# A change to a kernel

A Trainium2 kernel in raw Bass. Each change is traced through the code before it is run; then its result is given, and at the end why.

## The inputs

The reference program's inputs, by name, type and shape:

~~~text
L0_attn_hidden_states: float32 [16, 1024, 256]
L0_attn_in_proj_w: float32 [1024, 256]
L0_attn_conv_w: float32 [512, 1, 4]
L0_attn_conv_b: float32 [512]
L0_attn_x_proj_w: float32 [192, 128]
L0_attn_dt_proj_w: float32 [512, 16]
L0_attn_dt_proj_b: float32 [512]
L0_attn_A_log: float32 [512, 16]
L0_attn_Dskip: float32 [512]
L0_attn_out_proj_w: float32 [256, 512]
L0_ffn_w_gate: float32 [704, 256]
L0_ffn_w_up: float32 [704, 256]
L0_ffn_w_down: float32 [256, 704]
~~~

## The kernel

This version passes the check below. Parts that the changes do not touch are left out, as marked.

~~~python
from contextlib import ExitStack
import concourse.bass as bass
from concourse import mybir
F32 = mybir.dt.float32
BF16 = mybir.dt.bfloat16
U32 = mybir.dt.uint32
ALU = mybir.AluOpType
ACT = mybir.ActivationFunctionType
AX = mybir.AxisListType.X
P = 128
BATCH, SEQ, DM = 16, 1024, 256
HEADS, NST, RANK, TAPS = 4, 16, 16, 4
DI = HEADS * P
KM = DM // P
INNER = 704
HALF = INNER // 2
KI = -(-INNER // P)
PADI = KI * P
CH = 512
UNITS = BATCH * SEQ // CH * HEADS
TILES = BATCH * SEQ // P
STEPS = UNITS * NST
PER = SEQ // CH * HEADS
TRIP = PER * NST
BLK = 16
WROWS = 88
WCH = INNER // WROWS
EPS = 1e-5
EPS_COL = DM * (EPS * DM) ** 0.5
SCALE_MIN = 1e-12
POWER = 2.0 ** 22
EXP_BITS = 0x7F800000
ROUNDER = 1.5 * 2.0 ** 22
TIE = 2.0 ** -24 / 1.375
# ... lines 35 to 41 stand in the diff
ON_DVE = [g for g in range(STEPS) if g % NST not in BY_POOL]
ON_POOL = [g for g in range(STEPS) if g % NST in BY_POOL]
def of_dve(g):
    return g // NST * N_DVE + sum(n not in BY_POOL for n in range(g % NST))
def of_pool(g):
    return g // NST * N_POOL + sum(n in BY_POOL for n in range(g % NST))
# ... lines 48 to 51 left out
Q = P // 2
START = {"norm": 6, "pre": 2, "scan": 0, "post": -4}
COUNT = {"norm": TILES, "pre": UNITS, "scan": UNITS, "post": TILES}
LEAD, TRAIL = 8, 8
HALF_ST = NST // 2
def early_chunk(u):
    return u.mod(PER) < HEADS
def carry_count(u, half):
    return 2 * (u.val() // PER * HEADS + u.mod(HEADS)) + half + 1
class Ix:
# ... lines 62 to 65 left out
    def val(self, times=1, plus=0):
        return self.b * (self.per * times) + (self.k * times + plus)
    def mod(self, m):
        assert self.per % m == 0
        return self.k % m
    def div(self, m, times=1, plus=0):
        assert self.per % m == 0
        return self.b * (self.per // m * times) + (self.k // m * times + plus)
    def within(self, count):
        return not isinstance(self.b, int) or 0 <= self.val() < count
def wait(eng, sem, value):
    if isinstance(value, int) and value <= 0:
        return
    eng.wait_ge(sem, value)
# ... lines 80 to 86 left out
def build(nc, hidden, win_t, conv_w, conv_b, xw, dtw, dt_b, a_log, dskip, wo_t, w_gate, w_up, w_down,
# ... lines 88 to 90 left out
    with ExitStack() as ctx:
        def sb(name, shape, dt=F32):
            return ctx.enter_context(nc.sbuf_tensor(name, [P] + shape, dt))
        def bank(name):
            return ctx.enter_context(nc.psum_tensor(name, [P, 512], F32))
        def sem(name):
            return ctx.enter_context(nc.semaphore(name))
        ident = sb("ident", [P])
        swap = sb("swap", [P])
        sel = sb("sel", [NST, P], BF16)
        less = sb("less", [2, P], BF16)
        minus_half = sb("minus_half", [2])
        win = sb("win", [KM, 2 * DI])
# ... lines 104 to 109 stand in the diff
        aneg = sb("aneg", [HEADS, NST])
        dsk = sb("dsk", [HEADS])
        wo = sb("wo", [HEADS, DM])
        wg = sb("wg", [KM, INNER])
        wu = sb("wu", [KM, INNER])
        wd = sb("wd", [KI, DM])
        state = sb("state", [NST, CH])
        carry = sb("carry", [HEADS, NST])
        decay = sb("decay", [RING, CH])
        cs = sb("cs", [C_RING, 2, CH])
        brow = sb("brow", [WEIGHED_ROWS, CH])
        prod = sb("prod", [P_RING, 2, CH])
        delta = sb("delta", [2, CH])
        du = sb("du", [2, CH])
        uu = sb("uu", [4, CH])
        sz = sb("sz", [4, CH])
        pieces = sb("pieces", [2, CH], BF16)
        yg = sb("yg", [2, HEADS, CH])
        xearly = sb("xearly", [TAPS - 1 + CH])
        xlate = sb("xlate", [TAPS - 1 + CH])
        ycross = xlate[:, TAPS - 1:]
        halo = sb("halo", [HEADS, TAPS - 1])
        xdbl = sb("xdbl", [CH])
        hi = sb("hi", [CH], BF16)
        mid = sb("mid", [CH], BF16)
        xin = sb("xin", [2, DM + 1])
        sum1 = sb("sum1", [1])
        ve = sb("ve", [2, 2])
        xn = sb("xn", [2, DM + 1])
        xnt = sb("xnt", [2, KM, CH])
        xres = sb("xres", [2, DM])
        x1 = sb("x1", [4, DM])
        sum2 = sb("sum2", [1])
        v2_eps = sb("v2_eps", [DM + 1])
        v2 = v2_eps[:, 0:DM]
        vs = sb("vs", [3, DM // BLK])
# ... lines 146 to 148 left out
        hv = [hh[:, i, 0:INNER] for i in range(2)]
        hs = sb("hs", [3, INNER // BLK])
        hw = sb("hw", [HALF])
        ht = sb("ht", [KI, P])
        ot = sb("ot", [2, DM])
        db = [bank(f"db{i}") for i in range(3)]
        ybank = bank("ybank")
        pbank = bank("pbank")
# ... lines 157 to 162 stand in the diff
        zeroed = sem("zeroed")
        a_exp = sem("a_exp")
        a_ready = sem("a_ready")
        quantised = [sem(f"quantised_{w}") for w in ("gate", "up", "down")]
# ... lines 167 to 180 left out
        scanned = sem("scanned")
        weighted = sem("weighted")
        summed = sem("summed")
        cross_taken = sem("cross_taken")
# ... lines 185 to 191 stand in the diff
        conv_mm = sem("conv_mm")
        sz_done = sem("sz_done")
        u_done = sem("u_done")
        xd_mm = sem("xd_mm")
# ... lines 196 to 215 left out
        v_scale = sem("v_scale")
# ... lines 217 to 224 left out
        h_op = sem("h_op")
        h_scale = sem("h_scale")
# ... lines 227 to 234 left out
        c_rows = nc.dram_tensor("c_rows", (2, NST, CH), F32, kind="Internal").ap()
        b_rows = nc.dram_tensor("b_rows", (2, NST, CH), F32, kind="Internal").ap()
        block = ctx.enter_context(nc.Block())
        stage = [state[:, 4 * i:4 * i + 4, :].rearrange("p a b -> p (a b)") for i in range(4)]
        early = yg[:, :, :, :].rearrange("p a h c -> p (a h c)")
        W_GATE, W_UP, W_DOWN = range(3)
        GU_COLS, D_COLS = WCH * DM, KM * INNER
        w_raw = [stage[0][0:WROWS, 0:GU_COLS], stage[1][0:WROWS, 0:GU_COLS], early[:, 0:D_COLS]]
        w_tmp = [stage[2][0:WROWS, 0:GU_COLS], stage[3][0:WROWS, 0:GU_COLS], early[:, D_COLS:2 * D_COLS]]
        w_scale = [prod[0:rows, :, :].rearrange("p r t c -> p (r t) c")[:, w, 0:3 * P].rearrange("p (a b) -> p a b", a=3)[:, :, 0:cols // BLK]
                   for w, (rows, cols) in enumerate(((WROWS, GU_COLS), (WROWS, GU_COLS), (P, D_COLS)))]
# ... lines 246 to 249 left out
        def trips(eng, unit, behind=None):
            for j in range(-LEAD, PER):
# ... lines 252 to 254 left out
            for b in range(1, BATCH - 1):
                for j in range(PER):
                    unit(b, j)
            for j in range(PER + TRAIL):
                unit(BATCH - 1, j)
        def timetable(b, j, n):
            u = Ix(b, j, PER)
            def due(job, slot):
                if n != slot % NST:
                    return None
                o = u + (START[job] - slot // NST)
                return o if o.within(COUNT[job]) else None
            return u, due
        def blocks(ap):
            return ap.rearrange("p (n k) -> p n k", k=BLK)
        def spread(ap, n):
            return ap.unsqueeze(2).broadcast_to([ap.shape[0], n, BLK])
        @block.sync
        def _(sp):
            def const(dst, src):
                sp.dma_start(dst, src).then_inc(ld_const, 16)
            def constants(j):
# ... lines 277 to 286 left out
                const(dsk[:, :], dskip)
                const(sel[:, :, :], sel_c[:, 0:NST, :])
                const(wo[:, :, :], wo_t.rearrange("(h p) n -> p h n", p=P))
            sp.dma_start(ident[:, :], ident_c).then_inc(ld_ident, 16)
            def spread_c(u, p):
# ... lines 292 to 295 left out
                rows = c_rows[u.mod(2), 2 * p:2 * p + 2, :].rearrange("n c -> (n c)")
                sp.dma_start(cs[:, i % C_RING, :, :].rearrange("p n c -> p (n c)"),
                             rows.unsqueeze(0).broadcast_to([P, 2 * CH])).then_inc(c_landed[i % C_RING], 16)
            def copy_b(u, n):
                g = u.val(NST, n)
                i = of_pool(g)
                if n == BY_POOL[0]:
                    sp.wait_ge(b_written, u.val(16, 16))
                if i >= WEIGHED_ROWS:
                    wait(sp, scanned, ON_POOL[i - WEIGHED_ROWS] + 1)
                row = b_rows[u.mod(2), n:n + 1, :]
                sp.dma_start(brow[:, i % WEIGHED_ROWS, :], row.broadcast_to([P, CH])).then_inc(b_landed[i % WEIGHED_ROWS], 16)
            def step(b, j, n):
                u, due = timetable(b, j, n)
                if v := due("pre", 18):
# ... lines 311 to 325 left out
                if w := due("scan", 11):
                    spread_c(w, 7)
                if w := due("scan", -3):
# ... lines 329 to 341 stand in the diff
                    sp.dma_start(xres[:, t.mod(2), :], x_tiles[t.val()]).then_inc(ld_res[t.mod(2)], 16)
                if t := due("norm", -17):
                    wait(sp, var1_done, t.val(plus=-1))
                    wait(sp, var2_done, t.val(plus=-12))
                    sp.dma_start(xin[:, t.mod(2), 0:DM], x_tiles[t.val()]).then_inc(ld_x[t.mod(2)], 16)
# ... lines 347 to 354 left out
            for s in ot_free:
                sp.wait_ge(s, 16 + 16 * TILES // 2)
        CONSTS = 11 * 16
        @block.scalar
        def _(act):
            act.preload_act_table_set("exp_and_others")
            act.wait_ge(zeroed, 6)
            for w, dram in ((W_GATE, w_gate), (W_UP, w_up), (W_DOWN, w_down)):
                rows = w_raw[w].shape[0]
                act.dma_start(w_raw[w].rearrange("p (c k) -> p c k", k=dram.shape[1]),
                              dram.rearrange("(c p) k -> p c k", p=rows)).then_inc(ld_weight[w], 16)
            def decay_of(w, n):
                g = w.val(NST, n)
                if n == 0:
                    act.wait_ge(delta_done, w.val(plus=1))
                if n in BY_POOL:
                    wait(act, scanned, g + 1 - DB_BANKS)
                    out, done = db[g % DB_BANKS][:, :], decayed_psum
                else:
                    i = of_dve(g)
                    if i >= RING:
                        wait(act, scanned, ON_DVE[i - RING] + 1)
                    out, done = decay[:, i % RING, :], decayed
                act.activation(out, delta[:, w.mod(2), :], ACT.Exp,
                               scale=aneg[:, w.mod(HEADS), n:n + 1]).then_inc(done, 1)
            def keep_carry(w, half):
                if early_chunk(w):
                    rows = slice(half * HALF_ST, (half + 1) * HALF_ST)
                    wait(act, scanned, w.val(NST, (half + 1) * HALF_ST))
                    act.activation(carry[:, w.mod(HEADS), rows], state[:, rows, CH - 1],
                                   ACT.Copy).then_inc(carried, 1)
            def silu_gate(t, part):
# ... lines 387 to 390 left out
                act.activation(hv[t.mod(2)][:, part * HALF:(part + 1) * HALF], bank_a[:, 0:HALF],
                               ACT.Silu).then_inc(silu_g, 1)
            def fetch_h(t, part):
# ... lines 394 to 396 left out
                act.activation(ht[:, 3 * part:3 * part + 3, :],
                               bank_b[:, 0:3 * P].rearrange("p (k t) -> p k t", k=3),
                               ACT.Copy).then_inc(ht_done, 1)
            def step(b, j, n):
                u, due = timetable(b, j, n)
                if t := due("norm", 19):
                    act.wait_ge(xn_tp, t.val(plus=1))
                    wait(act, z_mm, t.div(4, 4, -4))
                    i = t.mod(4)
                    act.activation(xnt[:, t.mod(8) // 4, :, i * P:(i + 1) * P],
                                   bank_b[:, 0:DM].rearrange("p (k t) -> p k t", k=KM),
                                   ACT.Copy).then_inc(xnt_done, 1)
                if t := due("post", 54):
                    act.wait_ge(h_round, t.val(4, 2))
# ... lines 411 to 420 stand in the diff
                    decay_of(w, 0)
                if w := due("scan", -4):
# ... lines 423 to 438 stand in the diff
                    decay_of(w, 12)
                if w := due("scan", 8):
                    decay_of(w, 14)
                if w := due("scan", 9):
                    decay_of(w, 15)
                if v := due("pre", 17):
                    act.wait_ge(res_mm, v.val(2, 1))
                    act.activation(mid[:, :], pbank[:, :], ACT.Copy).then_inc(mid_done, 1)
# ... lines 447 to 450 left out
                if t := due("norm", -3):
                    act.wait_ge(ld_x[t.mod(2)], t.div(2, 16, 16))
                    wait(act, centred1, t.val())
                    x = xin[:, t.mod(2), 0:DM]
                    act.activation(x, x, ACT.Copy, accum_out=sum1[:, :]).then_inc(sum1_done, 1)
                if t := due("norm", -2):
                    act.wait_ge(sum1_done, t.val(plus=1))
                    wait(act, xn_tp, t.val(plus=-1))
                    act.activation(xn[:, t.mod(2), 0:DM], xin[:, t.mod(2), 0:DM], ACT.Identity, bias=sum1[:, 0:1],
                                   scale=-float(DM)).then_inc(centred1, 1)
                if t := due("norm", -1):
                    act.wait_ge(centred1, t.val(plus=1))
                    wait(act, rstd_done, t.val())
                    act.activation(xin[:, t.mod(2), :], xn[:, t.mod(2), :], ACT.Square, scale=DM ** -0.5,
                                   accum_out=ve[:, 0, 0:1]).then_inc(var1_done, 1)
                if t := due("norm", 14):
                    act.wait_ge(rstd_done, t.val(plus=1))
                    act.activation(xn[:, t.mod(2), 0:DM], xn[:, t.mod(2), 0:DM], ACT.Copy,
# ... lines 469 to 474 left out
                if t := due("post", 18):
                    act.wait_ge(sum2_done, t.val(plus=1))
                    wait(act, v_tp, t.val())
                    act.activation(v2, x1[:, t.mod(4), :], ACT.Identity, bias=sum2[:, 0:1],
                                   scale=-float(DM)).then_inc(centred2, 1)
                if t := due("post", 19):
# ... lines 481 to 483 left out
                    act.activation(xin[:, (t.val() + 1) % 2, :], v2_eps[:, :], ACT.Square, scale=DM ** -0.5,
                                   accum_out=ve[:, 1, 0:1]).then_inc(var2_done, 1)
                if t := due("post", 20):
                    act.wait_ge(rstd_done, t.val(plus=12))
                    act.activation(v2, v2, ACT.Copy, scale=ve[:, 1, 1:2]).then_inc(v_done, 1)
                if w := due("scan", 20):
# ... lines 490 to 492 left out
                    act.activation(ycross, cross[:, :], ACT.Copy).then_inc(cross_taken, 1)
# ... lines 494 to 501 left out
                if t := due("post", 24):
                    act.wait_ge(v_norm, t.val(plus=1))
                    wait(act, h_op, t.val(2))
                    act.activation(bank_b[:, 0:DM], v2, ACT.Abs, scale=POWER).then_inc(v_abs, 1)
                if t := due("post", 52):
# ... lines 507 to 509 left out
                    act.activation(cross[:, 0:HALF], hv[t.mod(2)][:, 0:HALF], ACT.Abs, scale=POWER).then_inc(h_abs, 1)
                if v := due("pre", 8):
# ... lines 512 to 515 left out
                    if v.mod(PER) < HEADS:
                        act.activation(xearly[:, TAPS - 1:], pbank[:, :], ACT.Copy).then_inc(x_evac, 1)
                        act.activation(halo[:, h, :], pbank[:, CH - TAPS + 1:], ACT.Copy).then_inc(x_evac, 1)
                    else:
                        wait(act, x_evac, v.val(2, -6))
                        act.activation(xlate[:, 0:TAPS - 1], halo[:, h, :], ACT.Copy).then_inc(x_evac, 1)
                        act.activation(xlate[:, TAPS - 1:], pbank[:, :], ACT.Copy).then_inc(x_evac, 1)
                if v := due("pre", 12):
                    act.preload_act_table_set("silu_and_others")
                    h = v.mod(HEADS)
                    act.wait_ge(conv_mm, v.val(plus=1))
                    wait(act, y_taken, v.val(plus=-3))
                    wait(act, du_done, v.val(plus=-3))
# ... lines 529 to 535 stand in the diff
                    act.wait_ge(v_tp, t.val(plus=1))
                    wait(act, gu_mm, t.val(4))
                    act.activation(vt[:, :, :], bank_b[:, 0:DM].rearrange("p (k t) -> p k t", k=KM),
                                   ACT.Copy).then_inc(vt_done, 1)
                if v := due("pre", 15):
# ... lines 541 to 545 left out
                    act.activation(hi[:, :], pbank[:, :], ACT.Copy).then_inc(xd_evac, 1)
                    act.activation(xdbl[:, :], pbank[:, :], ACT.Copy).then_inc(xd_evac, 1)
                if v := due("pre", 19):
                    act.wait_ge(res_mm, v.val(2, 2))
                    wait(act, b_spread, v.val(N_DVE, -N_DVE))
                    act.activation(pieces[:, v.mod(2), :], pbank[:, :], ACT.Copy).then_inc(pieces_done, 1)
                if due("post", 37) and not due("pre", 21):
                    act.preload_act_table_set("exp_and_others")
                if v := due("pre", 21):
# ... lines 555 to 558 left out
                    act.activation(delta[:, v.mod(2), :], pbank[:, :], ACT.Softplus,
# ... lines 560 to 564 left out
            def place(w):
                if w == W_DOWN:
                    act.wait_ge(zeroed, 1)
                    for k in range(KI):
                        rows = min(P, INNER - k * P)
                        act.wait_ge(wt_pe, 2 * KM + k + 1)
                        act.activation(wd[0:rows, k, :], (bank_a, bank_b)[k % 2][0:rows, 0:DM],
                                       ACT.Copy, scale=-1.0).then_inc(wt_act, 1)
                else:
                    dst, by = ((wg, 1.0), (wu, 1.0))[w]
                    for k in range(KM):
                        act.wait_ge(wt_pe, w * KM + k + 1)
                        act.activation(dst[:, k, 0:HALF], bank_a[:, 0:HALF], ACT.Copy, scale=by).then_inc(wt_act, 1)
                        act.activation(dst[:, k, HALF:INNER], bank_b[:, 0:HALF], ACT.Copy,
                                       scale=by).then_inc(wt_act, 1)
            def place_weight(j):
                if j == -4:
# ... lines 582 to 588 stand in the diff
        @block.gpsimd
        def _(pool):
            pool.memset(wd[:, :, :], 0.0).then_inc(zeroed, 1)
            pool.memset(xearly[:, 0:TAPS - 1], 0.0).then_inc(zeroed, 1)
            pool.memset(xn[:, :, DM:DM + 1], EPS_COL).then_inc(zeroed, 1)
            pool.memset(v2_eps[:, DM:DM + 1], EPS_COL).then_inc(zeroed, 1)
            pool.memset(minus_half[:, :], -0.5).then_inc(zeroed, 1)
            pool.memset(hh[:, :, :], 0.0).then_inc(zeroed, 1)
            for i in range(2):
                pool.memset(ot[:, i, :], 0.0).then_inc(ot_free[i], 16)
            pool.wait_ge(zeroed, 6)
            def rstd(t1, t2):
                if t1:
                    pool.wait_ge(var1_done, t1.val(plus=1))
                    wait(pool, xn_done, t1.val())
                if t2:
                    pool.wait_ge(var2_done, t2.val(plus=1))
                    wait(pool, v_done, t2.val())
                which = slice(0 if t1 else 1, 2 if t2 else 1)
                pool.tensor_tensor(ve[:, which, 1], ve[:, which, 0], minus_half[:, which],
                                   ALU.pow).then_inc(rstd_done, 1)
            def drive(w, n):
                g = w.val(NST, n)
                i = of_pool(g)
                s = i % WEIGHED_ROWS
                wait(pool, b_landed[s], 16 * (i // WEIGHED_ROWS + 1))
                pool.wait_ge(du_done, w.val(plus=1))
                pool.tensor_tensor(brow[:, s, :], brow[:, s, :], du[:, w.mod(2), :], ALU.mult).then_inc(db_pool, 1)
            def weigh(w, p):
# ... lines 618 to 622 left out
                pool.tensor_tensor(prod[:, r, :, :], state[:, 2 * p:2 * p + 2, :], cs[:, c, :, :],
                                   ALU.mult).then_inc(weighted, 1)
            def step(b, j, n):
# ... lines 626 to 642 left out
                if t := due("post", 22):
                    pool.wait_ge(v_scale, t.val(3, 3))
                    pool.tensor_tensor(blocks(v2), blocks(v2), spread(vs[:, 2, :], DM // BLK),
                                       ALU.mult).then_inc(v_norm, 1)
                if t := due("post", 26):
# ... lines 648 to 658 stand in the diff
                    wait(pool, db_done, v.val(N_DVE, -N_DVE))
                    wait(pool, db_pool, v.val(N_POOL, -N_POOL))
                    pool.tensor_tensor(du[:, v.mod(2), :], delta[:, v.mod(2), :], uu[:, v.mod(4), :],
                                       ALU.mult).then_inc(du_done, 1)
# ... lines 663 to 675 stand in the diff
                    hb = blocks(hv[t.mod(2)])
                    pool.tensor_tensor(hb, hb, spread(hs[:, 2, :], INNER // BLK),
                                       ALU.mult).then_inc(h_norm, 1)
                if t := due("post", 57):
                    pool.wait_ge(h_round, t.val(4, 4))
                    hb = blocks(hv[t.mod(2)])
                    pool.tensor_tensor(hb, hb, spread(hs[:, 1, :], INNER // BLK),
                                       ALU.mult).then_inc(h_quant, 1)
            def quantise(w, k):
                pool.wait_ge(quantised[w], k)
                s = w_scale[w]
                pool.tensor_tensor(blocks(w_raw[w]), blocks(w_raw[w]),
                                   spread(s[:, 2 if k == 3 else 1, :], s.shape[2]), ALU.mult).then_inc(quantised[w], 1)
# ... lines 689 to 693 left out
            def free_stage(j):
                if j == -1:
                    pool.wait_ge(quantised[W_DOWN], 10)
                if j == 0:
                    pool.wait_ge(wt_pe, 2 * KM + KI)
# ... lines 699 to 708 stand in the diff
                return dve.tensor_scalar(w.bitcast(U32), x.bitcast(U32), EXP_BITS, None, ALU.bitwise_and)
            def round_magic(x, w):
                return dve.tensor_scalar(w, w, 1.0, ROUNDER, ALU.max, ALU.mult)
            def round_up(x, w):
                return dve.tensor_tensor(x, x, w, ALU.add)
            def round_down(x, w):
                return dve.tensor_tensor(x, x, w, ALU.subtract)
            ROUND = (round_bits, round_magic, round_up, round_down)
            def quantise(w, k):
# ... lines 718 to 728 stand in the diff
                    dve.scalar_tensor_tensor(raw, raw, -TIE, raw, ALU.mult, ALU.add).then_inc(quantised[w], 1)
                if k >= 5:
                    ROUND[k - 5](raw, tmp).then_inc(quantised[w], 1)
            def round_up_h(t, part):
                dve.wait_ge(h_abs, t.val(2, part + 1))
                step_up(cross, HALF, hv[t.mod(2)][:, part * HALF:(part + 1) * HALF]).then_inc(h_round, 1)
# ... lines 735 to 743 stand in the diff
                    gated(t, 1)
# ... lines 745 to 751 stand in the diff
                if t := due("post", 25):
                    dve.wait_ge(v_abs, t.val(plus=1))
                    wait(dve, h_round, (t + -2).val(4, 4))
                    step_up(bank_b, DM, v2).then_inc(v_round, 1)
# ... lines 756 to 762 stand in the diff
                if t := due("post", 54):
                    round_up_h(t, 0)
                if t := due("post", 55):
                    round_up_h(t, 1)
            def magnitude(o, n):
                return o[:, 0:n].bitcast(BF16).rearrange("p (n h) -> p n h", h=2)[:, :, 1]
            def step_up(o, n, x):
                return dve.scalar_tensor_tensor(hw[:, 0:n], magnitude(o, n), ROUNDER, x, ALU.max, ALU.add)
            def step_down(o, n, x):
                return dve.scalar_tensor_tensor(x, magnitude(o, n), ROUNDER, hw[:, 0:n], ALU.max, ALU.subtract)
            def gated(t, part):
                hp = hv[t.mod(2)][:, part * HALF:(part + 1) * HALF]
                dve.wait_ge(gu_mm, t.val(4, 2 * part + 2))
                dve.wait_ge(silu_g, t.val(2, part + 1))
                dve.tensor_tensor(hp, hp, bank_b[:, 0:HALF], ALU.mult).then_inc(h_op, 1)
            def round_down_h(t, part):
                dve.wait_ge(h_round, t.val(4, 2 * part + 1))
                step_down(cross, HALF, hv[t.mod(2)][:, part * HALF:(part + 1) * HALF]).then_inc(h_round, 1)
            def behind(b, j, n, due):
                if t := due("post", 16):
                    dve.wait_ge(op_mm, t.val(plus=1))
                    dve.wait_ge(ld_res[t.mod(2)], t.div(2, 16, 16))
                    dve.tensor_tensor(x1[:, t.mod(4), :], bank_a[:, 0:DM], xres[:, t.mod(2), :],
                                      ALU.add).then_inc(x1_done, 1)
                if t := due("post", 73):
                    dve.wait_ge(dn_mm, t.val(plus=1))
                    dve.wait_ge(ot_free[t.mod(2)], t.div(2, 16, 16))
                    dve.tensor_tensor(ot[:, t.mod(2), :], bank_a[:, 0:DM], x1[:, t.mod(4), :],
# ... lines 791 to 803 stand in the diff
                    round_down_h(t, 1)
            def step(b, j, n):
                u, due = timetable(b, j, n)
                g1 = Ix(b, j * NST + n + 1, TRIP)
                if g1.within(STEPS) and g1.val() % NST not in BY_POOL:
# ... lines 809 to 813 left out
                    dve.tensor_tensor(t[:, :], t[:, :], du[:, gu % 2, :], ALU.mult).then_inc(db_done, 1)
                between(b, j, n, due)
                g = Ix(b, j * NST + n, TRIP)
                if g.within(STEPS):
                    h = u.mod(HEADS)
                    late = u.mod(PER) >= HEADS
                    bank_g = db[g.val() % DB_BANKS][:, :]
                    if n in BY_POOL:
# ... lines 822 to 834 left out
                    dve.tensor_tensor_scan(state[:, n, :], by, plus, start, ALU.mult, ALU.add).then_inc(scanned, 1)
# ... lines 836 to 841 left out
            def constants(j):
                if j == -4:
                    dve.wait_ge(a_exp, 1)
                    dve.tensor_scalar(aneg[:, :, :], aneg[:, :, :], -1.0, None, ALU.mult).then_inc(a_ready, 1)
                    dve.wait_ge(ld_const, CONSTS)
                    dve.tensor_scalar(win[:, :, :], win[:, :, :], -1.0, None, ALU.mult).then_inc(a_ready, 1)
                    dve.wait_ge(ld_ident, 16)
                    dve.tensor_copy(swap[:, 0:Q], ident[:, Q:P]).then_inc(a_ready, 1)
                    dve.tensor_copy(swap[:, Q:P], ident[:, 0:Q]).then_inc(a_ready, 1)
                    for h in range(HEADS):
# ... lines 852 to 857 stand in the diff
            trips(dve, unit, constants)
        @block.tensor
        def _(pe):
            pe.wait_ge(ld_ident, 16)
            pe.wait_ge(zeroed, 6)
            def step(b, j, n):
                u, due = timetable(b, j, n)
                side(b, u, due)
            def spread_b(g):
                gu, gn = g // NST, g % NST
                if gn == 0:
                    wait(pe, pieces_done, gu + 1)
                wait(pe, scanned, g + 1 - DB_BANKS)
                pe.matmul(db[g % DB_BANKS][:, :], sel[:, gn, :], pieces[:, gu % 2, :],
                          start=True, stop=True).then_inc(b_spread, 1)
            def sum_up(w, pairs):
                for p in pairs:
                    if p == 0:
                        wait(pe, y_taken, w.val())
# ... lines 877 to 879 left out
                    for k in range(2):
                        for r in range(2):
                            rows = slice(r * Q, (r + 1) * Q)
                            c = r ^ k
                            last = pe.matmul((ybank, cross)[k][c * Q:(c + 1) * Q, :], ident[rows, rows],
# ... lines 885 to 896 stand in the diff
                if part == 1:
                    pe.wait_ge(h_op, t.val(2, 1))
                elif (t + 11).within(TILES):
# ... lines 900 to 902 left out
                for k in range(KM):
                    last = pe.matmul(bank_b[:, 0:HALF], vt[:, k, :], wu[:, k, part * HALF:(part + 1) * HALF],
                                     start=(k == 0), stop=(k == KM - 1))
                last.then_inc(gu_mm, 1)
            def turn_h(t, part):
# ... lines 908 to 915 left out
                for k in range(3):
                    last = pe.transpose(bank_b[:, k * P:(k + 1) * P],
                                        hh[:, t.mod(2), (3 * part + k) * P:(3 * part + k + 1) * P],
                                        ident[:, :])
                last.then_inc(h_tp, 1)
            def gate(t, part, ks):
                for k in ks:
# ... lines 923 to 932 left out
                    last = pe.matmul(bank_a[:, 0:HALF], vt[:, k, :], wg[:, k, part * HALF:(part + 1) * HALF],
                                     start=(k == 0), stop=(k == KM - 1))
                if k == KM - 1:
                    last.then_inc(gu_mm, 1)
            def down(t, ks):
                for k in ks:
# ... lines 939 to 945 left out
                    last = pe.matmul(bank_a[:, 0:DM], ht[:, k, :], wd[:, k, :],
                                     start=(k == 0), stop=(k == KI - 1))
                if k == KI - 1:
                    last.then_inc(dn_mm, 1)
# ... lines 950 to 956 stand in the diff
                        wait(pe, o_done, t.val(plus=-3))
                for h in heads:
                    last = pe.matmul(bank_a[:, 0:DM], yg[:, t.mod(8) // 4, h, i * P:(i + 1) * P],
                                     wo[:, h, :], start=(h == 0), stop=(h == HEADS - 1))
                if h == HEADS - 1:
                    last.then_inc(op_mm, 1)
            def side(b, u, due):
                peeled = isinstance(b, int)
                def in_proj(v, part, k):
                    h = v.mod(HEADS)
                    return pe.matmul((pbank, bank_a)[part][:, :], win[:, k, part * DI + h * P:part * DI + (h + 1) * P],
                                     xnt[:, v.mod(8) // 4, k, :], start=(k == 0), stop=(k == KM - 1))
                if w := due("scan", -2):
                    spread_b(w.val(NST, 0))
                if w := due("scan", 0):
# ... lines 972 to 987 stand in the diff
                    spread_b(w.val(NST, 12))
                if w := due("scan", 12):
                    spread_b(w.val(NST, 14))
                if w := due("scan", 13):
                    spread_b(w.val(NST, 15))
# ... lines 993 to 1004 left out
                if v := due("pre", 6):
                    pe.wait_ge(xnt_done, v.div(4, 4, 4))
                    wait(pe, delta_done, v.val())
# ... lines 1008 to 1019 stand in the diff
                        wait(pe, sz_done, v.val())
                        wait(pe, x1_done, v.val(plus=-6))
                        wait(pe, silu_g, v.val(2, -14))
                    in_proj(v, 1, 0)
                if v := due("pre", 11):
                    in_proj(v, 1, 1).then_inc(z_mm, 1)
                if w := due("scan", 21):
                    pe.wait_ge(cross_taken, w.val(plus=1))
                    pe.matmul(ybank[:, :], swap[:, :], ycross, start=False, stop=True,
                              skip_group_check=True).then_inc(joined, 1)
                if v := due("pre", 16):
                    pe.wait_ge(xd_evac, v.val(2, 2))
                    pe.matmul(pbank[:, :], less[:, 0, :], hi[:, :], start=False, stop=True,
                              skip_group_check=True).then_inc(res_mm, 1)
                if v := due("pre", 18):
                    pe.wait_ge(mid_done, v.val(plus=1))
                    pe.matmul(pbank[:, :], less[:, 1, :], mid[:, :], start=False, stop=True,
                              skip_group_check=True).then_inc(res_mm, 1)
                if t := due("norm", 18):
# ... lines 1039 to 1043 left out
                    for k in range(KM):
                        last = pe.transpose(bank_b[:, k * P:(k + 1) * P], xn[:, t.mod(2), k * P:(k + 1) * P], ident[:, :])
                    last.then_inc(xn_tp, 1)
# ... lines 1047 to 1058 left out
                if v := due("pre", 20):
                    pe.wait_ge(pieces_done, v.val(plus=1))
                    pe.matmul(pbank[:, :], dtws[:, v.mod(HEADS), :], xdbl[:, :],
# ... lines 1062 to 1068 left out
                if t := due("post", 27):
# ... lines 1070 to 1074 left out
                    for k in range(KM):
                        last = pe.transpose(bank_b[:, k * P:(k + 1) * P], v2_eps[:, k * P:(k + 1) * P], ident[:, :])
                    last.then_inc(v_tp, 1)
# ... lines 1078 to 1081 left out
                if v := due("pre", 14):
                    pe.wait_ge(u_done, v.val(plus=1))
                    pe.matmul(pbank[:, :], xws[:, v.mod(HEADS), :], uu[:, v.mod(4), :],
# ... lines 1085 to 1092 left out
            def turn(w, j):
                raw = w_raw[w]
                pe.wait_ge(quantised[w], 10)
                wait(pe, sz_done, j + 3)
                pe.wait_ge(xnt_done, j + START["norm"])
                if w == W_DOWN:
                    for k in range(KI):
                        cols = min(P, INNER - k * P)
                        pe.wait_ge(wt_act, 4 * KM + max(0, k - 1))
                        for c in range(KM):
                            last = pe.transpose((bank_a, bank_b)[k % 2][0:cols, c * P:(c + 1) * P],
                                                raw[:, c * INNER + k * P:c * INNER + k * P + cols], ident[:, :])
                        last.then_inc(wt_pe, 1)
                    pe.wait_ge(wt_act, 4 * KM + KI)
                else:
                    for k in range(KM):
                        wait(pe, wt_act, 2 * (w * KM + k))
                        for c in range(WCH):
                            o = (bank_a, bank_b)[c // (WCH // 2)]
                            at = c % (WCH // 2) * WROWS
                            last = pe.transpose(o[:, at:at + WROWS], raw[:, c * DM + k * P:c * DM + (k + 1) * P],
                                                ident[0:WROWS, 0:WROWS])
                        last.then_inc(wt_pe, 1)
                    pe.wait_ge(wt_act, 2 * KM * (w + 1))
# ... lines 1117 to 1123 stand in the diff
def kernel(**inputs):
    import ml_dtypes
    import numpy as np
    import concourse.bacc as bacc
    from concourse.bass_utils import run_bass_kernel_spmd
    got = {k: np.asarray(a) for k, a in inputs.items()}
    def per_head(a):
        return a.reshape((HEADS, P) + a.shape[1:]).swapaxes(0, 1)
    rows = got["L0_attn_x_proj_w"].reshape(HEADS, RANK + 2 * NST, P)
    xw = np.zeros((P, HEADS, P), rows.dtype)
    dtw = np.zeros((P, HEADS, P), rows.dtype)
    for h in range(HEADS):
        dt_r, b_r, c_r = rows[h, :RANK].T, rows[h, RANK:RANK + NST].T, rows[h, RANK + NST:].T
# ... lines 1137 to 1141 left out
    ident = np.eye(P, dtype=np.float32)
# ... lines 1143 to 1152 left out
    arrays = {
# ... lines 1154 to 1166 left out
        "ident": ident,
# ... lines 1168 to 1172 left out
    args = [nc.dram_tensor(f"in_{k}", a.shape, mybir.dt.from_np(a.dtype), kind="ExternalInput").ap()
            for k, a in arrays.items()]
    res = nc.dram_tensor("out_x", (BATCH, SEQ, DM), F32, kind="ExternalOutput").ap()
# ... lines 1176 to 1178 left out
~~~

## The check

Each version is built for the chip and then run in the instruction-level simulator with its race detector on. The run must end, and the outputs must be finite and agree with the reference within bounds. A version can fail by a data race, a semaphore race, a deadlock, NaN or inf, wrong values, a read of memory that it has not written, or a refusal by the build. The simulator fills memory that was never written with NaN and refuses most reads of bytes that still belong to an earlier tile.

## Change 1, to the kernel above

~~~diff
--- before.py
+++ after.py
@@ -35,7 +35,7 @@
 RING = 6
 AHEAD = 6
 DB_BANKS = 3
-BY_POOL = (1, 5, 9, 13)
+BY_POOL = (1, 4, 7, 10, 13)
 N_POOL = len(BY_POOL)
 N_DVE = NST - N_POOL
 WEIGHED_ROWS = 2
@@ -104,6 +104,7 @@
         cw = sb("cw", [HEADS, TAPS])
         cb = sb("cb", [HEADS])
         cdiag = sb("cdiag", [HEADS, TAPS, P])
+        ddiag = sb("ddiag", [HEADS, Q])
         xws = sb("xws", [HEADS, P])
         dtws = sb("dtws", [HEADS, P])
         dtb = sb("dtb", [HEADS])
@@ -157,6 +158,8 @@
         cross = bank("cross")
         bank_a = bank("bank_a")
         bank_b = bank("bank_b")
+        h_most = bank_b[:, 3 * P:3 * P + INNER // BLK]
+        v_most = bank_b[:, 3 * P + INNER // BLK:3 * P + (INNER + DM) // BLK]
         ld_ident = sem("ld_ident")
         ld_const = sem("ld_const")
         ld_weight = [sem(f"ld_{w}") for w in ("gate", "up", "down")]
@@ -185,7 +188,6 @@
         joined = sem("joined")
         carried = sem("carried")
         y_taken = sem("y_taken")
-        yg_done = sem("yg_done")
         x_mm = sem("x_mm")
         z_mm = sem("z_mm")
         x_evac = sem("x_evac")
@@ -329,13 +331,15 @@
                     spread_c(w, 0)
                 if w := due("scan", -1):
                     spread_c(w, 1)
-                if w := due("scan", -6):
+                if w := due("scan", -4):
                     copy_b(w, 1)
-                if w := due("scan", -2):
-                    copy_b(w, 5)
+                if w := due("scan", -1):
+                    copy_b(w, 4)
                 if w := due("scan", 2):
-                    copy_b(w, 9)
-                if w := due("scan", 6):
+                    copy_b(w, 7)
+                if w := due("scan", 5):
+                    copy_b(w, 10)
+                if w := due("scan", 8):
                     copy_b(w, 13)
                 if t := due("post", 2):
                     wait(sp, x1_done, t.val(plus=-1))
@@ -411,10 +415,12 @@
                     act.activation(cross[:, 0:HALF], hv[t.mod(2)][:, HALF:INNER], ACT.Abs, scale=POWER).then_inc(h_abs, 1)
                 if w := due("scan", -1):
                     decay_of(w, 1)
-                if w := due("scan", 3):
-                    decay_of(w, 5)
-                if w := due("scan", 7):
-                    decay_of(w, 9)
+                if w := due("scan", 2):
+                    decay_of(w, 4)
+                if w := due("scan", 5):
+                    decay_of(w, 7)
+                if w := due("scan", 8):
+                    decay_of(w, 10)
                 if w := due("scan", 11):
                     decay_of(w, 13)
                 if w := due("scan", -6):
@@ -423,16 +429,14 @@
                     decay_of(w, 2)
                 if w := due("scan", -3):
                     decay_of(w, 3)
-                if w := due("scan", -2):
-                    decay_of(w, 4)
+                if w := due("scan", -1):
+                    decay_of(w, 5)
                 if w := due("scan", 0):
                     decay_of(w, 6)
-                if w := due("scan", 1):
-                    decay_of(w, 7)
                 if w := due("scan", 2):
                     decay_of(w, 8)
-                if w := due("scan", 6):
-                    decay_of(w, 10)
+                if w := due("scan", 3):
+                    decay_of(w, 9)
                 if w := due("scan", 6):
                     decay_of(w, 11)
                 if w := due("scan", 6):
@@ -529,7 +533,6 @@
                     wait(act, xd_mm, v.val(plus=-3))
                     act.activation(uu[:, v.mod(4), :], pbank[:, :], ACT.Silu, bias=cb[:, h:h + 1]).then_inc(u_done, 1)
                     act.wait_ge(z_mm, v.val(plus=1))
-                    wait(act, yg_done, v.val(plus=-3))
                     act.activation(sz[:, v.mod(4), :], bank_a[:, :], ACT.Silu).then_inc(sz_done, 1)
                     act.preload_act_table_set("exp_and_others")
                 if t := due("post", 28):
@@ -582,7 +585,7 @@
                     act.wait_ge(ld_const, CONSTS)
                     act.activation(aneg[:, :, :], alog, ACT.Exp).then_inc(a_exp, 1)
                 if j == -2:
-                    act.wait_ge(a_ready, 4 + HEADS * TAPS)
+                    act.wait_ge(a_ready, 4 + HEADS * (TAPS + 2))
                 for w in PLACE_AFTER.get(j, ()):
                     place(w)
             trips(act, unit, place_weight)
@@ -648,11 +651,6 @@
                     pool.wait_ge(v_round, t.val(2, 2))
                     pool.tensor_tensor(blocks(v2), blocks(v2), spread(vs[:, 1, :], DM // BLK),
                                        ALU.mult).then_inc(v_quant, 1)
-                if w := due("scan", 23):
-                    pool.wait_ge(y_taken, w.val(plus=1))
-                    pool.wait_ge(sz_done, w.val(plus=1))
-                    y = yg[:, w.mod(8) // 4, w.mod(4), :]
-                    pool.tensor_tensor(y, y, sz[:, w.mod(4), :], ALU.mult).then_inc(yg_done, 1)
                 if v := due("pre", 29):
                     pool.wait_ge(delta_done, v.val(plus=1))
                     pool.wait_ge(u_done, v.val(plus=1))
@@ -663,13 +661,15 @@
                 t1, t2 = due("norm", 3), due("post", 19)
                 if t1 or t2:
                     rstd(t1, t2)
-                if w := due("scan", -1):
+                if w := due("scan", -2):
                     drive(w, 1)
                 if w := due("scan", 1):
-                    drive(w, 5)
-                if w := due("scan", 5):
-                    drive(w, 9)
-                if w := due("scan", 11):
+                    drive(w, 4)
+                if w := due("scan", 4):
+                    drive(w, 7)
+                if w := due("scan", 7):
+                    drive(w, 10)
+                if w := due("scan", 10):
                     drive(w, 13)
                 if t := due("post", 51):
                     pool.wait_ge(h_scale, t.val(3, 3))
@@ -699,10 +699,10 @@
             trips(pool, unit, free_stage)
         @block.vector
         def _(dve):
-            def block_max(src, s):
-                return dve.tensor_reduce(s[:, 0, :], blocks(src), AX, ALU.max, apply_absolute_value=True)
-            def block_scale(s):
-                return dve.tensor_scalar(s[:, 1, :], s[:, 0, :], 1.0 / 6.0, SCALE_MIN, ALU.mult, ALU.max)
+            def block_max(src, most):
+                return dve.tensor_reduce(most, blocks(src), AX, ALU.max, apply_absolute_value=True)
+            def block_scale(most, s):
+                return dve.tensor_scalar(s[:, 1, :], most, 1.0 / 6.0, SCALE_MIN, ALU.mult, ALU.max)
             def block_recip(s):
                 return dve.reciprocal(s[:, 2, :], s[:, 1, :])
             def round_bits(x, w):
@@ -718,11 +718,11 @@
                 raw, tmp, s = w_raw[w], w_tmp[w], w_scale[w]
                 if k == 0:
                     dve.wait_ge(ld_weight[w], 16)
-                    block_max(raw, s).then_inc(quantised[w], 1)
+                    block_max(raw, s[:, 0, :]).then_inc(quantised[w], 1)
                 else:
                     dve.wait_ge(quantised[w], k)
                 if k == 1:
-                    block_scale(s).then_inc(quantised[w], 1)
+                    block_scale(s[:, 0, :], s).then_inc(quantised[w], 1)
                 if k == 2:
                     block_recip(s).then_inc(quantised[w], 1)
                 if k == 4:
@@ -735,9 +735,10 @@
             def between(b, j, n, due):
                 if w := due("scan", 22):
                     dve.wait_ge(joined, w.val(plus=1))
+                    dve.wait_ge(sz_done, w.val(plus=1))
                     wait(dve, op_mm, w.div(4, 4, -3))
-                    dve.scalar_tensor_tensor(yg[:, w.mod(8) // 4, w.mod(4), :], uu[:, w.mod(4), :], dsk[:, w.mod(HEADS):w.mod(HEADS) + 1],
-                                             ybank[:, :], ALU.mult, ALU.add).then_inc(y_taken, 1)
+                    dve.tensor_tensor(yg[:, w.mod(8) // 4, w.mod(4), :], ybank[:, :], sz[:, w.mod(4), :],
+                                      ALU.mult).then_inc(y_taken, 1)
                 if t := due("post", 37):
                     gated(t, 0)
                 if t := due("post", 39):
@@ -745,7 +746,7 @@
                 if t := due("post", 21):
                     dve.wait_ge(v_done, t.val(plus=1))
                     wait(dve, v_quant, t.val())
-                    block_max(v2, vs).then_inc(v_scale, 1)
+                    block_max(v2, v_most).then_inc(v_scale, 1)
                 if t := due("post", 22):
                     dve.wait_ge(v_scale, t.val(3, 2))
                     block_recip(vs).then_inc(v_scale, 1)
@@ -756,7 +757,7 @@
                 if t := due("post", 43):
                     dve.wait_ge(h_op, t.val(2, 2))
                     wait(dve, h_quant, t.val())
-                    block_max(hv[t.mod(2)], hs).then_inc(h_scale, 1)
+                    block_max(hv[t.mod(2)], h_most).then_inc(h_scale, 1)
                 if t := due("post", 44):
                     dve.wait_ge(h_scale, t.val(3, 2))
                     block_recip(hs).then_inc(h_scale, 1)
@@ -791,13 +792,13 @@
                                       ALU.add).then_inc(o_done, 1)
                 if t := due("post", 21):
                     dve.wait_ge(v_scale, t.val(3, 1))
-                    block_scale(vs).then_inc(v_scale, 1)
+                    block_scale(v_most, vs).then_inc(v_scale, 1)
                 if t := due("post", 25):
                     dve.wait_ge(v_round, t.val(2, 1))
                     step_down(bank_b, DM, v2).then_inc(v_round, 1)
                 if t := due("post", 43):
                     dve.wait_ge(h_scale, t.val(3, 1))
-                    block_scale(hs).then_inc(h_scale, 1)
+                    block_scale(h_most, hs).then_inc(h_scale, 1)
                 if t := due("post", 54):
                     round_down_h(t, 0)
                 if t := due("post", 55):
@@ -852,6 +853,10 @@
                         for k in range(TAPS):
                             dve.tensor_scalar(cdiag[:, h, k, :], ident[:, :], cw[:, h, k:k + 1], None,
                                               ALU.mult).then_inc(a_ready, 1)
+                        for r in range(2):
+                            rows = slice(r * Q, (r + 1) * Q)
+                            dve.tensor_scalar(ddiag[rows, h, :], ident[rows, rows], dsk[rows, h:h + 1], None,
+                                              ALU.mult).then_inc(a_ready, 1)
                 if j == -1:
                     dve.wait_ge(wt_pe, 2 * KM)
             dve.wait_ge(zeroed, 6)
@@ -885,12 +890,10 @@
                                              prod[rows, p % P_RING, k, :], start=(p == 0), stop=(k == 1 and p == PAIRS - 1),
                                              tile_position=(r * Q, c * Q), skip_group_check=True)
                     last.then_inc(summed, 1)
-            def conv_tap(v, taps):
+            def conv_tap(v, k):
                 x = xearly if v.mod(PER) < HEADS else xlate
-                pe.wait_ge(x_evac, v.val(2, 2))
-                for k in taps:
-                    last = pe.matmul(pbank[:, :], cdiag[:, v.mod(HEADS), k, :], x[:, k:k + CH],
-                                     start=(k == 0), stop=(k == TAPS - 1))
+                last = pe.matmul(pbank[:, :], cdiag[:, v.mod(HEADS), k, :], x[:, k:k + CH],
+                                 start=False, stop=(k == TAPS - 1), skip_group_check=True)
                 if k == TAPS - 1:
                     last.then_inc(conv_mm, 1)
             def up(t, part):
@@ -950,7 +953,7 @@
             def project(t, heads):
                 i = t.mod(4)
                 if heads[0] == 0:
-                    pe.wait_ge(yg_done, t.div(4, 4, 4))
+                    pe.wait_ge(y_taken, t.div(4, 4, 4))
                     if (t + 6).within(UNITS):
                         pe.wait_ge(sz_done, t.val(plus=7))
                     else:
@@ -972,16 +975,14 @@
                     spread_b(w.val(NST, 2))
                 if w := due("scan", 1):
                     spread_b(w.val(NST, 3))
-                if w := due("scan", 2):
-                    spread_b(w.val(NST, 4))
+                if w := due("scan", 3):
+                    spread_b(w.val(NST, 5))
                 if w := due("scan", 4):
                     spread_b(w.val(NST, 6))
-                if w := due("scan", 5):
-                    spread_b(w.val(NST, 7))
                 if w := due("scan", 6):
                     spread_b(w.val(NST, 8))
-                if w := due("scan", 8):
-                    spread_b(w.val(NST, 10))
+                if w := due("scan", 7):
+                    spread_b(w.val(NST, 9))
                 if w := due("scan", 9):
                     spread_b(w.val(NST, 11))
                 if w := due("scan", 10):
@@ -1008,12 +1009,26 @@
                     in_proj(v, 0, 0)
                 if v := due("pre", 7):
                     in_proj(v, 0, 1).then_inc(x_mm, 1)
+                v, w = due("pre", 9), due("scan", 9)
+                if v:
+                    x = xearly if v.mod(PER) < HEADS else xlate
+                    pe.wait_ge(x_evac, v.val(2, 2))
+                if w:
+                    pe.wait_ge(u_done, w.val(plus=1))
+                for r in range(2):
+                    rows, others = slice(r * Q, (r + 1) * Q), slice((1 - r) * Q, (2 - r) * Q)
+                    if v:
+                        pe.matmul(pbank[rows, :], cdiag[rows, v.mod(HEADS), 0, rows], x[rows, 0:CH], start=True,
+                                  stop=False, tile_position=(r * Q, r * Q), skip_group_check=True)
+                    if w:
+                        pe.matmul(cross[others, :], ddiag[rows, w.mod(HEADS), :], uu[rows, w.mod(4), :],
+                                  start=False, stop=False, tile_position=(r * Q, (1 - r) * Q), skip_group_check=True)
                 if v := due("pre", 9):
-                    conv_tap(v, (0, 1))
+                    conv_tap(v, 1)
                 if v := due("pre", 10):
-                    conv_tap(v, (2,))
+                    conv_tap(v, 2)
                 if v := due("pre", 11):
-                    conv_tap(v, (3,))
+                    conv_tap(v, 3)
                 if v := due("pre", 10):
                     wait(pe, o_done, v.val(plus=-9))
                     if v.val() < 10:
@@ -1117,7 +1132,7 @@
             def turn_weight(j):
                 if j == -3:
                     pe.wait_ge(ld_const, CONSTS)
-                    pe.wait_ge(a_ready, 4 + HEADS * TAPS)
+                    pe.wait_ge(a_ready, 4 + HEADS * (TAPS + 2))
                 for w in PLACE_AFTER.get(j, ()):
                     turn(w, j)
             trips(pe, unit, turn_weight)
~~~

### Trace

1. The hunks in order.
- `BY_POOL` becomes (1, 4, 7, 10, 13): N_POOL 5, N_DVE 11, so `of_dve`, `of_pool`, ring slots and counts shift.
- New SBUF `ddiag` [HEADS, Q], 1024 bytes per partition.
- `h_most` = `bank_b` columns 384:428, `v_most` = 428:444.
- `yg_done` is removed.
- SP `copy_b` slots: -4, -1, 2, 5, 8.
- ACT decays: the pool states and the DVE states move. The ACT wait on `yg_done` before `sz` goes.
- `a_ready` total becomes 4 + 4*6 = 28 on ACT and later on PE.
- Pool loses its `yg *= sz` block; `drive` slots become -2, 1, 4, 7, 10.
- DVE `block_max` and `block_scale` take a separate maximum operand, in PSUM for v and h.
- DVE at scan 22 now forms `ybank * sz`.
- DVE builds `ddiag`.
- `conv_tap` takes one tap; tap 0 becomes two 64x64 tiles, interleaved with `ddiag` matmuls into `cross`.
- `project` waits on `y_taken`.
- PE `spread_b` slots follow the new set.

2. Do the pool rows deadlock? With WEIGHED_ROWS 2, copy 1 is at the previous unit's n=12 and waits for its n=10; copy 4 at n=15 waits for n=13; copy 7 at slot 2 waits for n=1; copy 10 at 5 for n=4; copy 13 at 8 for n=7. Each awaited scan belongs to an earlier step. Unit 1 starts at i=5, so slot parity flips, but `16 * (i // WEIGHED_ROWS + 1)` counts by i and stays right: i=5 uses slot 1 with 48. A later DMA on that slot waits for `scanned`, which follows the `drive` that consumed the count. `drive(w, 1)` at n=14 follows the same engine's `du` write at pre 29, n=13, through `du_done`. This closes.

3. Do ACT decays keep the order that `decayed` counts? Issue is 0@-6, 2@-4, 3@-3, 5@-1, 6@0, 8@2, 9@3, 11@6, 12@6, 14@8, 15@9, and the next 0 comes at n=10. It increases. With RING 6, the next unit's 0 (i=11) waits for index 5, n=8; 5 at n=15 waits for n=12; 6 at 0 waits for the previous n=14; 8 at 2 waits for n=15; 12 at 6 waits for n=3; 15 at 9 waits for n=6. No wait points forward.

4. PSUM decays and `spread_b` share db[g % 3]. States 1, 4, 7, 10 and 13 of a unit land in one bank. decay 4 waits `scanned` for g-3, which is state 1, and so on; `spread_b(5)` waits for state 2 and `spread_b(9)` for state 6. DVE needs spread n+1 during step n, and each spread is issued on PE one or more slots before that. `pieces` and `du` guards use N_DVE and N_POOL, so they scale. This closes.

5. Is `sz` safe without `yg_done`? ACT still has `wait(act, y_taken, v.val(plus=-3))` in pre 12. For v=4 this is y_taken >= 1, and the increment now sits on the multiply that reads `sz[0]`. DVE waits `sz_done` at w+1. `project` reads `yg` after y_taken >= 4 for tile 0, now the last write. Closed by the `then_inc(y_taken, 1)` on the multiply.

6. `ddiag`: counts are 1 + 1 + 2 = 4, then 6 per head, 28 in all; PE waits 28 at j=-3. Its input `dsk` is covered by `ld_const` CONSTS. Each half writes 64 partitions with 64 columns from `ident[rows, rows]`. The PE product puts D*u of rows r into `cross` at the other half, and `swap` brings it back into `ybank`, matching the layout c = r ^ 1 of `sum_up`. The values agree with the old `uu * dsk + ybank`.

7. Does `start=False` into `cross` at scan 9 follow `sum_up` with p == 0? The `sum_up` call sites are left out, so that order cannot be checked. `uu` is read by PE before `joined`, hence before `y_taken` lets ACT overwrite it. Tap 0 starts both halves of `pbank` separately, and the off-diagonal blocks of `cdiag` are zero. The two row tiles write different quadrants of each bank in the pair loop. The wait on `x_evac` stays ahead of tap 0, and later taps follow on PE. Nothing printed fails here.

8. `v_most` and `h_most`: fp32 writes by VectorE into PSUM are legal, and each `block_scale` has one PSUM input. Other printed users of `bank_b` reach column 383 at most (`turn_h`, 3*P), so bytes do not overlap. Does anything order the bank itself? The Trainium skill's PSUM page states that two engines on one bank and quadrant collide even at disjoint columns, with an error and wrong reads or dropped writes.

9. At n=5, DVE `between` runs `gated(t, 0)` (post 37), which increments `h_op` to 2t+1, and next `block_max(v2, v_most)` (post 21) for the tile one unit later. That second instruction waits only `v_done` and `v_quant`, then writes `bank_b` columns 428:444 on all partitions. `behind` then reads them at the same step.

10. PE `up(t, 1)` has one wait, `pe.wait_ge(h_op, t.val(2, 1))`, and then writes `bank_b[:, 0:HALF]`. For t=10, h_op = 21 releases PE while DVE goes on to `block_max` of tile 12 - 1 = 11. PE waits for no `v_scale` there, and DVE waits for no `gu_mm` of part 1 before its write. The next such wait is `gated(t, 1)` at post 39, n=7. The call slot of `up` is left out, but it must complete before n=7's `gated` and cannot begin before n=5's increment, so it falls in this window. PE-write and DVE-write on the same bank are unordered.

11. At n=11 `block_max(hv, h_most)` of post 43 waits `h_op` and `h_quant`; PE post 27 transposes v into `bank_b` in the same step, and ACT evacuates it at post 28. DVE's step 11 needs spread 12 from PE slot 10, which does not cover the slot 11 transposes. Some waits of post 27 are left out, so this second pair is weaker; the first stands on printed lines.

12. Could the old code already have had this? Formerly the maxima went to `vs[:, 0, :]` and `hs[:, 0, :]` in SBUF, so `bank_b` handoffs were chained by data. The new sharing adds accesses with no chain, and no printed PE or ACT wait was altered to cover them.

13. Weighing: steps 2 to 6 close, step 7 rests on an unseen call order. The fault met first is the `bank_b` conflict of steps 9 and 10, recurring for almost every tile. The remaining doubt is whether the detector judges PSUM by bank or only by bytes, since the columns are disjoint. The forecast is a race by PSUM bank conflict, between PE `up(t, 1)` and DVE `block_max(v2, v_most)`.

Verdict before the run: it fails with a data race (chance of passing: 42 in 100).

### Result

The version failed with a data race.

~~~text
PsumBankConflict: PSUM bank conflict (core 0): PE WRITE(bank_b) and the earlier DVE READ(bank_b) both use PSUM bank 7, partitions 0-31, and nothing orders them: the earlier instruction is DVE instruction #240 and engine PE is only synchronized with DVE instructions through #239.
Prior Instruction I-29589 : DVE TensorScalarPtr wait:S[v_scale]>=4 out=[dt.float32@vs_set+16:[[48, 128], [1, 16]]] in=[dt.float32@bank_b_set+428:[[512, 128], [1, 16]], 0.16666666666666666, 0.000000000001] op0=AluOpType.mult reverse0=False op1=AluOpType.max reverse1=False apply_transpose=False is_tensor_scalar_addr=False is_scalar_tensor_tensor=False is_tensor_tensor_scan=False negate_second_output=False  update:S[v_scale]++1
Current Instruction I-46490 :  PE Matmult wait:S[h_op]>=1 out=[dt.float32@bank_b_set:[[512, 128], [1, 352]]] in=[dt.float32@wu_set+352:[[1408, 128], [1, 352]], dt.float32@vt_set:[[256, 128], [1, 128]]] start_tensor_calc=True stop_tensor_calc=False tile_size=(128, 128) tile_position=(0, 0) 
~~~

## Trying a fix

Steps 9 and 10 found it: the matmul is `up(t, 1)` of tile 0 (`h_op` >= 1), the earlier read tile 1's `block_scale` (`v_scale` >= 4). PE needs `v_scale` 3t+5. Step 11's `h_most` pair gets `h_scale` waits before `v_tp` and in `turn_h`.

~~~diff
--- before.py
+++ after.py
@@ -900,4 +900,6 @@
                 if part == 1:
                     pe.wait_ge(h_op, t.val(2, 1))
+                    if (t + 1).within(TILES):
+                        pe.wait_ge(v_scale, t.val(3, 5))
                 elif (t + 11).within(TILES):
                     pe.wait_ge(xnt_done, t.val(plus=12))
@@ -909,4 +911,6 @@
                 last.then_inc(gu_mm, 1)
             def turn_h(t, part):
+                if (t + 1).within(TILES):
+                    pe.wait_ge(h_scale, t.val(3, 5))
                 pe.wait_ge(h_quant, t.val(plus=1))
                 if part == 1:
@@ -1088,4 +1092,5 @@
                     else:
                         wait(pe, h_op, t.val(2))
+                    wait(pe, h_scale, t.val(3, -1))
                     for k in range(KM):
                         last = pe.transpose(bank_b[:, k * P:(k + 1) * P], v2_eps[:, k * P:(k + 1) * P], ident[:, :])
~~~

Each wait counts the `block_scale` that last reads the maxima, so PE enters `bank_b` only afterwards. DVE step 5 needs `spread_b` 6 from PE slot 4, and step 11 needs 12 from slot 10, so no cycle shows if `turn_h` runs at slot 10 or later, which is likely. The guards drop the absent tile after the last. An unseen `turn_h` slot and the `cross` order of step 7 remain the risks; a pass is more likely than not. Chance of passing: 68 in 100.

The patched version passed the check.

The pass confirms the new order and no deadlock: `v_scale` 3t+5 is tile t+1's `block_scale`, the read that the message names. Step 10 named `block_max` instead. The patch cures the fault, keeps the maxima in PSUM and gives up the overlap of those PE writes with the DVE scale work. No run tested the two `h_scale` waits alone; `turn_h`'s slot was left out and guessed at. The patched version was not run on a chip.

## Why change 1 failed

The rule that decides is on the Trainium skill's PSUM page: ordering goes by bank and quadrant, so disjoint columns do not help. Before the change the maxima lay in `vs[:, 0, :]` and `hs[:, 0, :]`, in SBUF, where PE writes nothing. On a chip, if the two overlap in time, the skill page gives error 1004 and mostly wrong read data (not run).

The trace in hindsight. The verdict and the kind of fault were right, though not the DVE instruction named; steps 8 to 10 decided it, by placing `v_most` in the bank that `up(t, 1)` writes with only an `h_op` wait.

Step 10 is false in "PE-write and DVE-write on the same bank are unordered": PE is synchronized through #239, and `block_max` precedes #240, so it is ordered. The unordered access is the later read by `block_scale`, which step 9 had noted. Step 13 names the same wrong pair.

The result settles step 13's doubt: the checker judges by bank and partitions (bank 7, partitions 0-31), not by bytes. The call slot of `up` in step 10 and the waits of post 27 in step 11 rested on left-out lines, as did step 7's `sum_up` order, which the patched version leaves alone and which passed. Step 11's possible second fault never showed in a run; the patched version adds waits for it, so whether the left-out waits already covered it stays open.

To carry over. When a small scratch value moves into unused columns of a shared PSUM bank, check every access to it, the later reads as well as the write, for an ordering with each other engine's use of that bank in the same 32-partition quadrants.
